# A change to a kernel

A Trainium2 kernel in raw Bass. Each change is traced through the code before it is run; then its result is given, and at the end why.

## The inputs

The reference program's inputs, by name, type and shape:

~~~text
L0_attn_x: float32 [1, 4096, 256]
L0_attn_ln_gamma: float32 [256]
L0_attn_ln_beta: float32 [256]
L0_attn_W_up: float32 [256, 256]
L0_attn_b_up: float32 [256]
L0_attn_conv_w: float32 [128, 1, 3]
L0_attn_conv_b: float32 [128]
L0_attn_W_delta: float32 [128, 128]
L0_attn_b_delta: float32 [128]
L0_attn_W_B: float32 [128, 64]
L0_attn_W_C: float32 [128, 64]
L0_attn_A_log: float32 [128, 64]
L0_attn_D: float32 [128]
L0_attn_W_down: float32 [128, 256]
L0_attn_b_down: float32 [256]
L0_ffn_gate: float32 [256, 8]
L0_ffn_experts_w1: float32 [8, 256, 1024]
L0_ffn_experts_w2: float32 [8, 1024, 256]
L0_ffn_experts_w3: float32 [8, 256, 1024]
~~~

## The kernel

This version passes the check below. Parts that the changes do not touch are left out, as marked.

~~~python
from contextlib import ExitStack
import numpy as np
import concourse.bass as bass
from concourse import mybir
P = 128
T, D, E, I, N = 4096, 256, 8, 1024, 64
NT = T // P
CH = 512
NC = T // CH
TC = CH // P
PAIRS = P // 2
QUADS = PAIRS // 4
PAIR_COUNT = NC * PAIRS
SLOT = 256
SH = SLOT // P
FULL = 2 * T // SLOT
# ... lines 17 to 24 stand in the diff
SETS = 4
YH_RING = 6
# ... lines 27 to 34 stand in the diff
PRODUCT_AT = {18: "delta", 21: "b", 24: "c"}
DOWN_AT = {6: 0, 8: 1}
# ... lines 37 to 52 left out
        elif at in DOWN_AT and c > 0:
# ... lines 54 to 65 left out
TURNS = [t for here in BY_PAIR for t in here]
# ... lines 67 to 74 left out
def mamba_and_experts(nc, x, gam, bet, w_up, b_up, conv_w, conv_b, w_dl, b_dl, w_b2, w_c2, a_log,
                      dvec, w_dn, b_dn, gate, w_all, c_ident, c_upper, c_pick, c_win, c_first,
                      c_start, c_token, out):
    with ExitStack() as ctx:
        def sb(name, shape, dt=F32):
# ... lines 80 to 91 stand in the diff
        wring = sb("wring", [P, KS, WROW])
        arena = sb("arena", [P, 24 * CH])
        stack = sb("stack", [P, 2, 2, CH], F32R)
        pick = sb("pick", [P, 2 * QUADS, P], F32R)
        tails = sb("tails", [P, 2, CH])
# ... lines 97 to 103 stand in the diff
        gt = sb("gt", [P, 2, SLOT])
        ue = sb("ue", [P, 2, SLOT])
        hid = sb("hid", [P, 4, SLOT])
        ident = sb("ident", [P, P])
# ... lines 108 to 110 left out
        wdn = sb("wdn", [P, D])
        vec = sb("vec", [P, 12])
        half = sb("half", [P, 5])
        bdn = sb("bdn", [P, D])
# ... lines 115 to 121 stand in the diff
        wup = hid[:, 0:2, :]
        upper, cpick = hid[:, 2, 0:P], hid[:, 2, P:P + 32]
        ones, first, start, token = (hid[:, 3, a:b] for a, b in ((0, P), (P, P + E), (P + E, P + E + TILES),
                                                                 (P + E + TILES, P + E + TILES + NT)))
        gsb = hid[:, 3, 2 * P - 2 * E:2 * P].rearrange("p (h e) -> p h e", h=2)
        w_in = ue[:, :, 0:P]
# ... lines 128 to 145 stand in the diff
            return rep[:, :, :].rearrange("p c t -> p (c t)")[:, c * (CH + 2) + at:c * (CH + 2) + at + CH]
        def cols(c):
            return slice(c * CH, (c + 1) * CH)
# ... lines 149 to 155 left out
        banks = [ctx.enter_context(nc.psum_tensor(f"bank{i}", [P, 512], F32)) for i in range(8)]
        a_bank, du_bank, y_bank = banks[0:2], banks[2:4], banks[4]
        gu_bank, o_bank = banks[5:7], banks[7]
# ... lines 159 to 171 stand in the diff
        s_stack = [sem("s_stack0"), sem("s_stack1")]
        s_dl = [sem(f"s_dl{i}") for i in range(D_RING)]
        s_tails, s_sel, s_exp, s_bm, s_scan = (sem(k) for k in ("s_tails", "s_sel", "s_exp", "s_bm", "s_scan"))
        s_carry, s_hc, s_red, s_gt2, s_gated = (sem(k) for k in ("s_carry", "s_hc", "s_red", "s_gt2", "s_gated"))
        s_dn, s_add, s_bias = (sem(k) for k in ("s_dn", "s_add", "s_bias"))
        s_w = [sem(f"s_w{i}") for i in range(KS)]
        s_xg, s_tr = sem("s_xg"), sem("s_tr")
        s_gu, s_xgT, s_th, s_gt, s_ue, s_hid = (sem(k) for k in ("s_gu", "s_xgT", "s_th", "s_gt", "s_ue", "s_hid"))
        s_o, s_oev = sem("s_o"), sem("s_oev")
        s_res = sem("s_res")
        s_ld = [sem(f"s_ld{k}") for k in range(SETS)]
        s_again = sem("s_again")
        s_st = [sem("s_st0"), sem("s_st1")]
        s_f, s_tf, s_mix, s_fin = (sem(k) for k in ("s_f", "s_tf", "s_mix", "s_fin"))
# ... lines 186 to 188 left out
        def ge(eng, s, n):
            if n > 0:
                eng.wait_ge(s, n)
        block = ctx.enter_context(nc.Block())
        @block.sync
        def _(sp):
            sp.dma_start(ident[:, :], c_ident).then_inc(s_first, 16)
# ... lines 196 to 202 stand in the diff
                             (wup, w_up.rearrange("(h p) c -> p h c", p=P)), (wdl[:, :], w_dl),
                             (w_in[:, 0, :], w_b2), (w_in[:, 1, :], w_c2), (wdn[:, :], w_dn),
                             (a_neg[:, :], a_log.rearrange("(c n) k -> n c k", c=2)),
                             (vec[:, 0:2], gam), (vec[:, 2:4], bet), (vec[:, 4:6], b_up),
# ... lines 207 to 216 stand in the diff
                for n, name in enumerate(("hi", "lo")):
                    sp.dma_start(parts_d[n, :, cols(c)], stage(name)).then_inc(s_partd, 16)
# ... lines 219 to 240 left out
            for s in range(PAIR_COUNT):
                c, at = s // PAIRS, s % PAIRS
                if at == TAILS_AT:
                    sp.wait_ge(s_lr, NC)
                    ge(sp, s_dn, 2 * c)
                    sp.dma_start(tails[:, :, :], tails_d[:, :, cols(c)]).then_inc(s_tails, 16)
                for name, cc, r in work_at(s):
                    if name == "store":
# ... lines 249 to 255 stand in the diff
                for turn, i, k in BY_PAIR[s]:
                    if turn == "step" and k == 0 and i:
# ... lines 258 to 269 left out
            sp.wait_ge(s_res, 16 * SH * TILES)
# ... lines 271 to 288 left out
        def _(pool):
            pool.wait_ge(s_mask, 2)
            pool.wait_ge(s_cst, 16 * CONSTS)
            chosen = cpick.rearrange("p (a c) -> p a c", c=2).unsqueeze(2).broadcast_to([P, QUADS, N, 2])
            for part in range(2):
# ... lines 294 to 310 stand in the diff
                    pool.wait_ge(s_bcev, 2 * c + 2)
                pool.wait_ge(s_scan, s + 1)
                ge(pool, s_red, (s - P_RING) // 4 + 1)
# ... lines 314 to 320 stand in the diff
                k = KS * i + kk
                pool.wait_ge(s_gt, k + 1)
                pool.wait_ge(s_ue, k + 1)
                ge(pool, s_o, k - 3)
                pool.tensor_tensor(hid[:, k % 4, :], gt[:, k % 2, :], ue[:, k % 2, :], ALU.mult).then_inc(s_hid, 1)
# ... lines 326 to 347 stand in the diff
            after_turns(BY_PAIR[PAIR_COUNT - 1])
            after_turns(BY_PAIR[PAIR_COUNT])
            scatter_results(TILES - 1)
            for c in range(NC):
                k = c % SETS
                pool.wait_ge(s_ld[k], 32 * (c // SETS + 1))
                pool.tensor_tensor(rows_of(4 * k), rows_of(4 * k), rows_of(4 * k + 2), ALU.add).then_inc(s_f, 1)
        @block.scalar
        def _(act):
            for q in range(4):
                act.wait_ge(s_stat, 8 * q + 3)
                act.activation(root[:, 8 * q:8 * q + 8], ve[:, 8 * q:8 * q + 8], ACT.Sqrt).then_inc(s_root, 1)
                for c in (2 * q, 2 * q + 1):
                    act.wait_ge(s_xtr, c + 1)
                    ge(act, s_logit, c - 1)
                    for h in range(2):
                        ins = act.activation(colsT[c % 2][:, h, :], banks[2 * (c % 2) + h][:, :], ACT.Copy)
                    ins.then_inc(s_xev, 1)
            act.wait_ge(s_stat, 35)
            act.activation(root2, ve2, ACT.Sqrt).then_inc(s_root, 1)
            act.wait_ge(s_cst, 16 * CONSTS)
            act.activation(a_neg[:, :], a_neg[:, :], ACT.Exp).then_inc(s_aneg, 1)
            act.wait_ge(s_stat, 40)
            act.wait_ge(s_setup, 1)
# ... lines 372 to 378 stand in the diff
                if c < 2:
                    act.wait_ge(s_logit, NC - 1 + c)
                ge(act, s_lr, c - 1)
                for h in range(2):
                    src = banks[h] if c == 0 else gu_bank[h]
                    ins = act.activation(colsT[c % 2][:, h, :], src[:, :], ACT.Identity,
                                         bias=vec[:, 2 + h:3 + h], scale=vec[:, h:h + 1])
                ins.then_inc(s_yev, 1)
            def evict_halves(c):
# ... lines 388 to 392 left out
                act.activation(b_rep[:, cols(c)], right[:, :], ACT.Identity, bias=half[:, 4:5], scale=0.5).then_inc(s_lrev, 1)
            def tanhs(c):
                act.wait_ge(s_cv, c + 1)
                act.activation(stage("thl"), stage("cv"), ACT.Tanh)
                act.activation(stage("thr"), b_rep[:, cols(c)], ACT.Tanh).then_inc(s_tanh, 1)
            def softplus(c, part):
                if part == 0:
                    act.wait_ge(s_dp, c + 1)
                    act.activation(stage("ex"), product_bank(c, "delta")[:, :], ACT.Abs, bias=vec[:, 10:11]).then_inc(s_sp, 1)
                elif part == 1:
                    act.wait_ge(s_sp, 3 * c + 1)
                    act.activation(stage("ex"), stage("ex"), ACT.Exp, scale=-1.0).then_inc(s_sp, 1)
# ... lines 405 to 407 left out
            def evict_b(c):
                act.wait_ge(s_bc, 2 * c + 1)
                act.wait_ge(s_ud, 2 * c + 1)
                act.activation(b_rep[:, cols(c)], product_bank(c, "b")[:, :], ACT.Copy).then_inc(s_bcev, 1)
            def evict_c(c):
                act.wait_ge(s_bc, 2 * c + 2)
                act.activation(of_chunk(c_rep, c, 2), product_bank(c, "c")[:, :], ACT.Copy).then_inc(s_bcev, 1)
            def load_delta(s):
                c, ch = s // PAIRS, 32 * (s % 4) + 2 * ((s % PAIRS) // 4)
                if s % PAIRS == 0:
                    act.wait_ge(s_partd, STORES * (c + 1))
# ... lines 419 to 429 stand in the diff
                               ).then_inc(s_xgT, 1)
            def tanh_and_up(i, kk):
                k, bank = KS * i + kk, bank_of(("step", i, kk))
                act.wait_ge(s_gu, k + 1)
                ge(act, s_gt, k)
                act.activation(th[:, :], bank[:, 0:SLOT], ACT.Tanh, scale=0.5).then_inc(s_th, 1)
                ge(act, s_hid, k - 1)
# ... lines 437 to 445 stand in the diff
                r, k = (4 * q) % H_RING, q % QUADS
                act.activation(carry[:, 4 * k:4 * k + 4], h_ring[:, r:r + 4, CH - 1], ACT.Copy).then_inc(s_carry, 1)
            def turns(here):
# ... lines 449 to 456 stand in the diff
                        evict_b(i)
                    elif turn == "c":
                        evict_c(i)
                    elif turn == "step":
# ... lines 461 to 471 left out
            act.wait_ge(s_rex, 1)
            act.activation(small(4, NT), small(3, NT), ACT.Exp).then_inc(s_rex2, 1)
# ... lines 474 to 481 left out
            act.wait_ge(s_table, 1)
            for s in range(D_RING - 1):
                load_delta(s)
            for s in range(PAIR_COUNT):
# ... lines 486 to 489 left out
                act.activation(a_bank[s % 2][:, :], dl_ring[:, s % D_RING, :], ACT.Exp,
                               scale=a_neg[:, s % PAIRS:s % PAIRS + 1]).then_inc(s_exp, 1)
# ... lines 492 to 495 left out
                for name, c, r in work_at(s):
                    if name == "tanh":
                        tanhs(c)
                    elif name == "log":
# ... lines 500 to 508 stand in the diff
            evict_out(TILES - 1)
            for c in range(NC):
# ... lines 511 to 528 stand in the diff
                n_st[0] += 1
                ins.then_inc(s_stat, 1)
                v.wait_ge(s_stat, n_st[0])
            def refine(rs, root, ve):
                stat_step(v.reciprocal(rs, root))
                stat_step(v.tensor_tensor(root, rs, rs, ALU.mult))
                stat_step(v.tensor_tensor(root, root, ve, ALU.mult))
                stat_step(v.tensor_scalar(root, root, -0.5, 1.5, ALU.mult, ALU.add))
                stat_step(v.tensor_tensor(rs, rs, root, ALU.mult))
            for q in range(4):
# ... lines 539 to 545 stand in the diff
                stat_step(ins)
                stat_step(v.tensor_scalar(ve[:, own], mv[:, own, 1], EPS, None, ALU.add))
# ... lines 548 to 554 stand in the diff
            stat_step(v.tensor_tensor(ve2, ve2, rs, ALU.mult))
            stat_step(v.tensor_scalar(ve2, ve2, EPS, None, ALU.add))
            v.wait_ge(s_mask, 1)
            v.tensor_tensor(mask[:, :], quarter[:, 0:2], quarter[:, 2:4], ALU.add).then_inc(s_mask, 1)
            v.wait_ge(s_cst, 16 * CONSTS)
# ... lines 560 to 563 left out
            v.tensor_scalar(half[:, 4:5], vec[:, 5:6], 0.5, None, ALU.mult).then_inc(s_setup, 1)
# ... lines 565 to 567 left out
            v.tensor_scalar(a_neg[:, :], a_neg[:, :], -1.0, None, ALU.mult).then_inc(s_setup, 1)
            def conv(c, tap):
                cv = stage("cv")
                if tap == 0:
                    ge(v, s_partd, STORES * c)
                    v.wait_ge(s_lrev, c + 1)
                    v.tensor_scalar(cv, of_chunk(c_rep, c, 2), half[:, 2:3], half[:, 3:4], ALU.mult, ALU.add).then_inc(s_cvs, 1)
                else:
                    v.wait_ge(s_cvs, 2 * c + tap)
                    v.scalar_tensor_tensor(out=cv, in0=of_chunk(c_rep, c, 2 - tap), scalar=half[:, 2 - tap:3 - tap],
                                           in1=cv, op0=ALU.mult, op1=ALU.add).then_inc(s_cvs if tap == 1 else s_cv, 1)
            def silu(c, part):
                if part == 0:
                    v.wait_ge(s_tanh, c + 1)
                    v.scalar_tensor_tensor(out=stage("u"), in0=stage("thl"), scalar=1.0, in1=stage("cv"),
                                           op0=ALU.add, op1=ALU.mult).then_inc(s_u, 1)
                elif part == 1:
                    v.scalar_tensor_tensor(out=stage("sr"), in0=stage("thr"), scalar=1.0, in1=b_rep[:, cols(c)],
                                           op0=ALU.add, op1=ALU.mult).then_inc(s_ud, 1)
                else:
                    v.wait_ge(s_u, c + 1)
                    v.wait_ge(s_ud, 2 * c + 1)
                    v.scalar_tensor_tensor(out=stage("ud"), in0=stage("u"), scalar=vec[:, 11:12], in1=stage("sr"),
                                           op0=ALU.mult, op1=ALU.mult).then_inc(s_ud, 1)
# ... lines 592 to 595 left out
            def split(c, part):
# ... lines 597 to 599 left out
                if part == 0:
                    v.wait_ge(s_sp, 3 * c + 3)
                    v.tensor_scalar(wm, stage("ex"), 1.0, -1.0, ALU.add, ALU.add).then_inc(s_dlt, 1)
# ... lines 603 to 622 left out
            def link(ins):
                n_rt[0] += 1
                ins.then_inc(s_rt, 1)
                v.wait_ge(s_rt, n_rt[0])
            v.wait_ge(s_logit, NC)
            def ne(a):
                return a.rearrange("p (n e) -> p n e", e=E)
# ... lines 630 to 632 left out
            m1, m2, den = small(2, NT), ring[:, 17, 32:64], ring[:, 17, 64:96]
# ... lines 634 to 645 left out
            v.tensor_tensor(apart, m2, m1, ALU.subtract).then_inc(s_rex, 1)
            v.tensor_tensor(msk.rearrange("p (e n) -> p n e", n=NT), ne(hot1), ne(hot2), ALU.add).then_inc(s_cnt, 1)
# ... lines 648 to 650 left out
            incl, excl, slotf, tmp = small(8), small(9), small(10), small(1)
            iv, xv, sv = (a.rearrange("p (e n) -> p e n", n=NT) for a in (incl, excl, slotf))
            cnt, pad, ends, shift, need = (ring[:, 17, 96 + 8 * k:104 + 8 * k] for k in range(5))
            v.wait_ge(s_cnt, 2)
            v.wait_ge(s_ones, 1)
# ... lines 656 to 664 left out
            link(v.tensor_tensor_scan(out=ends, data0=ones[:, 0:E], data1=pad, initial=0.0, op0=ALU.mult, op1=ALU.add))
            link(v.tensor_tensor(shift, ends, pad, ALU.subtract))
            link(v.tensor_tensor(shift, shift, xv[:, :, 0], ALU.subtract))
            link(v.tensor_tensor(slotf, excl, banks[7][:, 0:256], ALU.add))
# ... lines 669 to 690 stand in the diff
                                 ends.unsqueeze(1).broadcast_to([P, TILES, E]), ALU.is_ge))
            link(v.tensor_reduce(te2, tl, AX.X, ALU.add))
            link(v.tensor_scalar(new, te2, float(E), None, ALU.is_lt))
            link(v.tensor_copy(live_i[:, :], new))
# ... lines 695 to 698 left out
            v.tensor_copy(new_i[:, :], new).then_inc(s_table, 1)
            v.wait_ge(s_table, 1)
            def mult(s):
                c = s // PAIRS
                if s % PAIRS == 0:
                    v.wait_ge(s_bcev, 2 * c + 1)
                v.wait_ge(s_sel, s + 1)
                ge(v, s_scan, s - B_RING + 1)
                v.tensor_tensor(b_ring[:, s % B_RING, :], du_bank[s % 2][:, :], b_rep[:, cols(c)], ALU.mult).then_inc(s_bm, 1)
            def scan(s):
# ... lines 709 to 713 left out
                v.tensor_tensor_scan(out=h_ring[:, s % H_RING, :], data0=a_bank[s % 2][:, :],
                                     data1=b_ring[:, s % B_RING, :], initial=carry[:, q:q + 1],
                                     op0=ALU.mult, op1=ALU.add).then_inc(s_scan, 1)
            def gates(here):
                for turn, i, kk in here:
                    if turn == "step":
# ... lines 720 to 723 left out
                        v.scalar_tensor_tensor(out=gt[:, k % 2, :], in0=th[:, :], scalar=1.0,
                                               in1=bank_of((turn, i, kk))[:, 0:SLOT], op0=ALU.add, op1=ALU.mult).then_inc(s_gt, 1)
            def gate_chunk(c):
                v.wait_ge(s_red, QUADS * (c + 1))
                v.wait_ge(s_tails, 16 * (c + 1))
                v.tensor_tensor(gated, y_bank[:, :], tails[:, 0, :], ALU.mult).then_inc(s_gt2, 1)
                v.wait_ge(s_gt2, c + 1)
                v.tensor_tensor(gated, gated, tails[:, 1, :], ALU.add).then_inc(s_gated, 1)
            def add_rows(c, h):
                v.wait_ge(s_dn, 2 * c + h + 1)
                v.wait_ge(s_bias, c + 1)
                rows = xn[:, c * TC + 2 * h:c * TC + 2 * h + 2, 0:D]
                v.tensor_tensor(rows, rows, bank_of(("down", c, h))[:, :].rearrange("p (n c) -> p n c", c=D), ALU.add
                                ).then_inc(s_add, 1)
            for s in range(PAIR_COUNT):
                mult(s)
# ... lines 740 to 745 stand in the diff
                if c and at - 2 in DOWN_AT:
                    add_rows(c - 1, DOWN_AT[at - 2])
# ... lines 748 to 764 left out
            for c in range(NC):
                tf, mix = rows_of(TANH_AT[c % 2]), rows_of(4 * (c % SETS))
                v.wait_ge(s_tf, c + 1)
                v.scalar_tensor_tensor(out=tf, in0=tf, scalar=1.0, in1=mix, op0=ALU.add, op1=ALU.mult).then_inc(s_mix, 1)
                v.wait_ge(s_mix, 2 * c + 1)
                v.scalar_tensor_tensor(out=tf, in0=tf, scalar=0.5, in1=xn[:, c * TC:(c + 1) * TC, 0:D],
                                       op0=ALU.mult, op1=ALU.mult).then_inc(s_mix, 1)
                v.wait_ge(s_mix, 2 * c + 2)
                ge(v, s_st[c % 2], 16 * (c // 2))
                v.tensor_tensor(rows_of(OUT_AT[c % 2]), tf, x_again[c], ALU.add).then_inc(s_fin, 1)
        @block.tensor
        def _(pe):
            pe.wait_ge(s_first, 16 * 3)
            def transpose_chunk(src, n0, pair):
                for h in range(2):
                    for n in range(TC):
                        ins = pe.transpose(pair[h][:, n * P:(n + 1) * P], src[:, n0 + n, h * P:(h + 1) * P], ident[:, :])
                return ins
            def logits(c):
                pe.wait_ge(s_xev, c + 1)
                for n in range(TC):
                    for h in range(2):
                        ins = pe.matmul(banks[6][:, (c * TC + n) * E:(c * TC + n + 1) * E], colsT[c % 2][:, h, n * P:(n + 1) * P],
                                        gsb[:, h, :], start=(h == 0), stop=(h == 1))
                ins.then_inc(s_logit, 1)
            for c in range(NC):
                pe.wait_ge(s_norm1, c + 1)
                ge(pe, s_xev, c - 1)
                transpose_chunk(xn, c * TC, banks[2 * (c % 2):2 * (c % 2) + 2]).then_inc(s_xtr, 1)
# ... lines 794 to 796 left out
            def transpose_y(c):
# ... lines 798 to 800 left out
                elif c == 1:
                    pe.wait_ge(s_rt, 1)
                else:
                    pe.wait_ge(s_lrev, c)
                transpose_chunk(yh, (c % YH_RING) * TC, banks[0:2] if c == 0 else gu_bank).then_inc(s_ytr, 1)
            def left_right(c):
                pe.wait_ge(s_yev, c + 1)
                if c == 1:
                    pe.wait_ge(s_slot, 1)
                ge(pe, s_lrev, c)
                for m, bank in enumerate((banks[2], banks[3]) if c == 0 else (o_bank, gu_bank[0])):
                    for h in range(2):
                        ins = pe.matmul(bank[:, :], wup[:, h, m * P:(m + 1) * P], colsT[c % 2][:, h, :],
                                        start=(h == 0), stop=(h == 1))
                ins.then_inc(s_lr, 1)
            def product(c, kind):
# ... lines 817 to 819 left out
                pe.matmul(product_bank(c, kind)[:, :], w, stage("u"), start=True, stop=True).then_inc(s_dp if kind == "delta" else s_bc, 1)
            pe.wait_ge(s_cst, 16 * CONSTS)
            transpose_y(0)
            left_right(0)
            pe.wait_ge(s_cnt, 1)
            pe.wait_ge(s_ones, 1)
            pe.matmul(banks[7][:, 0:256], upper, small(7), start=True, stop=True)
            pe.matmul(banks[7][:, 256:512], ones[:, :], small(7), start=True, stop=True).then_inc(s_cnt, 1)
            transpose_y(1)
            pe.wait_ge(s_setup, 2)
# ... lines 830 to 835 stand in the diff
            def if_live(tile, products, bank, done):
                if tile < FULL:
# ... lines 838 to 843 left out
                with pe.Else():
                    pe.matmul(bank[:, 0:2], ident[:, :], ident[:, 0:2], start=True, stop=True).then_inc(done, 1)
# ... lines 846 to 853 stand in the diff
                                    p_ring[:, (4 * q + g) % P_RING, :], start=(i == 0), stop=(i == QUADS - 1),
                                    skip_group_check=True)
                ins.then_inc(s_red, 1)
            def down(c, h):
                pe.wait_ge(s_gated, c + 1)
                for n in range(2):
                    ins = pe.matmul(bank_of(("down", c, h))[:, n * D:(n + 1) * D], gated[:, (2 * h + n) * P:(2 * h + n + 1) * P],
                                    wdn[:, :], start=True, stop=True)
                ins.then_inc(s_dn, 1)
            def expert_out(k):
# ... lines 864 to 867 left out
                def products():
                    for s in range(SH):
                        ins = pe.matmul(o_bank[:, s * D:(s + 1) * D], hid[:, k % 4, s * P:(s + 1) * P],
# ... lines 871 to 874 left out
            def transpose_rows(i):
                bank = bank_of(("rows", i, 0))
                pe.wait_ge(s_xg, 32 * (i + 1))
                def products():
                    for h in range(2):
                        for s in range(SH):
                            ins = pe.transpose(bank[:, h * SLOT + s * P:h * SLOT + (s + 1) * P],
# ... lines 882 to 884 left out
            def gate_and_up(i, kk):
# ... lines 886 to 889 left out
                def products():
                    for m in range(2):
                        for h in range(2):
                            ins = pe.matmul(bank[:, m * SLOT:(m + 1) * SLOT], wring[:, kk, (2 * m + h) * P:(2 * m + h + 1) * P],
                                            xgT[:, i % 2, h, :], start=(h == 0), stop=(h == 1))
                    return ins
                if_live(i, products, bank, s_gu)
            def spread(s):
# ... lines 898 to 903 stand in the diff
            def bank_free(n):
# ... lines 905 to 907 left out
                kind, t, k = TURNS[n - 2]
# ... lines 909 to 916 left out
                else:
                    pe.wait_ge(s_bcev, 2 * t + 1 + "bc".index(kind))
            def turns(here):
                for turn in here:
                    kind, t, k = turn
# ... lines 922 to 930 left out
                    else:
                        product(t, kind)
            spread(0)
# ... lines 934 to 939 stand in the diff
                    transpose_y(s // 2 + 2)
# ... lines 941 to 979 left out
~~~

## The check

Each version is built for the chip and then run in the instruction-level simulator with its race detector on. The run must end, and the outputs must be finite and agree with the reference within bounds. A version can fail by a data race, a semaphore race, a deadlock, NaN or inf, wrong values, a read of memory that it has not written, or a refusal by the build. The simulator fills memory that was never written with NaN and refuses most reads of bytes that still belong to an earlier tile.

## Change 1, to the kernel above

~~~diff
--- before.py
+++ after.py
@@ -17,8 +17,11 @@
 TILES = FULL + E - 1
 KS = I // P
 WROW = 2 * 2 * P + D
-ROW = D + 2
-PADS = SH
+BLOCKS = 2 * NT
+HALVES = TILES * SH
+BATCH = 4
+BATCHES = BLOCKS // BATCH
+EARLY = 8
 TR = 4
 LAG = 3
 H_RING, P_RING, B_RING, D_RING = 8, 8, 2, 4
@@ -27,8 +30,8 @@
 EPS = 1e-5
 F32, F32R, I32, U32 = mybir.dt.float32, mybir.dt.float32r, mybir.dt.int32, mybir.dt.uint32
 ALU, ACT, AX = mybir.AluOpType, mybir.ActivationFunctionType, mybir.AxisListType
-SCATTERS_FIRST = 6
-MOE_FIRST = 62
+MOE_FIRST = 16
+PLACED_AT = 6
 MOE_LIVE, LIVE_TILES = 484, 35
 WORK_AT = dict(conv=11, tanh=15, silu=16, clip=19, log=20, split=23, store=32, stack=36)
 WORK_PARTS = dict(conv=3, silu=3, log=2, split=7)
@@ -80,12 +83,12 @@
             return ctx.enter_context(nc.sbuf_tensor(name, shape, dt))
         def sem(name):
             return ctx.enter_context(nc.semaphore(name))
-        x_sorted = nc.dram_tensor("x_sorted", [TILES * SLOT, ROW], F32).ap()
-        results = nc.dram_tensor("results", [2 * T + PADS * P, D], F32).ap()
+        xn_d = nc.dram_tensor("xn_d", [T, D], F32).ap()
+        results = nc.dram_tensor("results", [2 * T + P, D], F32).ap()
         delta_d = nc.dram_tensor("delta_d", [P, T], F32).ap()
         parts_d = nc.dram_tensor("parts_d", [2, P, T], F32).ap()
         tails_d = nc.dram_tensor("tails_d", [P, 2, T], F32).ap()
-        xn = sb("xn", [P, NT, ROW])
+        xn = sb("xn", [P, NT, D])
         b_rep = sb("b_rep", [P, T])
         c_rep = sb("c_rep", [P, NC, CH + 2])
         spare = sb("spare", [P, 7, CH])
@@ -97,7 +100,13 @@
         carry = sb("carry", [P, PAIRS])
         a_neg = sb("a_neg", [P, PAIRS])
         xg = sb("xg", [P, SH, D])
-        goal = sb("goal", [P, TILES, SH, 2])
+        dest = sb("dest", [P, HALVES], U32)
+        source = sb("source", [P, HALVES], U32)
+        weight = sb("weight", [P, HALVES])
+        place = sb("place", [P, HALVES])
+        iota = sb("iota", [P, P])
+        halves = sb("halves", [P, HALVES])
+        beyond = sb("beyond", [P, 1])
         xgT = sb("xgT", [P, 2, 2, SLOT])
         o_sb = sb("o_sb", [P, SH, D])
         th = sb("th", [P, SLOT])
@@ -115,7 +124,7 @@
         mask = sb("mask", [P, 2])
         quarter = sb("quarter", [P, 4])
         rs2 = sb("rs2", [P, NT])
-        route = sb("route", [P, 6, NT])
+        route = sb("route", [P, 8, NT])
         row_i = sb("row_i", [P, TILES], I32)
         new_i = sb("new_i", [P, TILES], I32)
         live_i = sb("live_i", [P, TILES], I32)
@@ -128,18 +137,25 @@
         yh = wring[:, :, :].rearrange("p k c -> p (k c)").rearrange("p (n c) -> p n c", c=D)
         gated = tails[:, 0, :]
         colsT = (xgT[:, :, :, :].rearrange("p a h t -> p a (h t)"), tails)
-        prob, slot_i, dest_i = (route[:, 2 * k:2 * k + 2, :] for k in range(3))
-        slot_i, dest_i = slot_i.bitcast(U32), dest_i.bitcast(U32)
+        prob, slot_hi, slot_lo, goal = (route[:, 2 * k:2 * k + 2, :] for k in range(4))
         ring = arena[:, :].rearrange("p (r t) -> p r t", t=CH)
         h_ring, p_ring = ring[:, 0:H_RING, :], ring[:, H_RING:H_RING + P_RING, :]
         b_ring = ring[:, H_RING + P_RING:H_RING + P_RING + B_RING, :]
         dl_ring = ring[:, H_RING + P_RING + B_RING:H_RING + P_RING + B_RING + D_RING, :]
-        pad_rows = arena[:, 0:PADS * ROW].rearrange("p (v c) -> p v c", c=ROW)
         stat = ring[:, 14, 0:6 * NT].rearrange("p (n k) -> p n k", k=6)
         mv = ring[:, 14, 192:192 + 2 * NT].rearrange("p (n k) -> p n k", k=2)
         rs, ve, root, ve2, root2 = (ring[:, 14, 256 + NT * k:256 + NT * (k + 1)] for k in range(5))
         def small(k, n=NT * E):
             return ring[:, 16 + k // 2, (k % 2) * 256:(k % 2) * 256 + n]
+        def columns(b):
+            return (xg, o_sb)[b % 2][:, :, :].rearrange("p s c -> p (s c)").rearrange("p (n c) -> p n c", c=P)
+        def hots(b):
+            home = ring[:, 22:24, :].rearrange("p a t -> p (a t)") if b % 2 == 0 else b_rep[:, T - 2 * CH:T]
+            return home[:, 0:BATCH * 2 * HALVES].rearrange("p (n a h) -> p n a h", n=BATCH, a=2)
+        def blocks(rep, b):
+            return rep[:, b // (NT // BATCH), (b * BATCH) % NT:(b * BATCH) % NT + BATCH]
+        def batches_at(s):
+            return range(EARLY + 2 * s, min(EARLY + 2 * s + 2, BATCHES))
         def stage(name):
             return spare[:, dict(cv=0, dlt=0, thl=1, ud=1, thr=2, sr=2, u=3, hi=3, ex=4, ln=5, lo=5, wm=6, du=6)[name], :]
         def of_chunk(rep, c, at):
@@ -159,13 +175,14 @@
         def bank_of(turn):
             return gu_bank[NUMBER[turn] % 2]
         def product_bank(c, kind):
-            return bank_of((kind, c, 0)) if c else banks[dict(delta=0, b=1, c=4)[kind]]
+            return bank_of((kind, c, 0)) if c else banks[dict(delta=0, b=1, c=2)[kind]]
         s_x = [sem(f"s_x{i}") for i in range(4)]
-        s_first, s_cst, s_pad, s_ones, s_pre, s_mask, s_pick = (sem(k) for k in ("s_first", "s_cst", "s_pad", "s_ones", "s_pre", "s_mask", "s_pick"))
+        s_first, s_cst, s_ones, s_mask, s_pick, s_xst = (sem(k) for k in ("s_first", "s_cst", "s_ones", "s_mask", "s_pick", "s_xst"))
         s_setup, s_aneg, s_norm1, s_yh, s_stat, s_root = (sem(k) for k in ("s_setup", "s_aneg", "s_norm1", "s_yh", "s_stat", "s_root"))
         s_xtr, s_xev, s_ytr, s_yev = (sem(k) for k in ("s_xtr", "s_xev", "s_ytr", "s_yev"))
         s_lr, s_lrev, s_logit = (sem(k) for k in ("s_lr", "s_lrev", "s_logit"))
-        s_rt, s_rex, s_rex2, s_cnt, s_slot, s_table, s_scat, s_meta = (sem(k) for k in ("s_rt", "s_rex", "s_rex2", "s_cnt", "s_slot", "s_table", "s_scat", "s_meta"))
+        s_rt, s_rex, s_rex2, s_cnt, s_slot, s_table = (sem(k) for k in ("s_rt", "s_rex", "s_rex2", "s_cnt", "s_slot", "s_table"))
+        s_val, s_hot, s_perm, s_placed = (sem(k) for k in ("s_val", "s_hot", "s_perm", "s_placed"))
         s_cvs, s_cv, s_tanh, s_u, s_ud = (sem(k) for k in ("s_cvs", "s_cv", "s_tanh", "s_u", "s_ud"))
         s_dp, s_bc, s_bcev, s_sp, s_dlt = (sem(k) for k in ("s_dp", "s_bc", "s_bcev", "s_sp", "s_dlt"))
         s_partd = sem("s_partd")
@@ -196,7 +213,7 @@
             sp.dma_start(gsb[:, :, :], gate.rearrange("(h p) e -> p h e", p=P)).then_inc(s_first, 16)
             sp.dma_start(token[:, :], c_token).then_inc(s_first, 16)
             for q in range(4):
-                sp.dma_start(xn[:, 8 * q:8 * q + 8, 0:D],
+                sp.dma_start(xn[:, 8 * q:8 * q + 8, :],
                              x[0, 1024 * q:1024 * q + 1024, :].rearrange("(n p) c -> p n c", p=P)).then_inc(s_x[q], 16)
             for dst, src in ((cpick, c_pick), (upper, c_upper), (win[:, :], c_win.rearrange("(c n) w -> n c w", c=2)),
                              (first[:, :], c_first), (start[:, :], c_start),
@@ -207,10 +224,10 @@
                              (vec[:, 6:9], conv_w), (vec[:, 9:10], conv_b), (vec[:, 10:11], b_dl),
                              (vec[:, 11:12], dvec), (bdn[:, :], b_dn.partition_broadcast(P))):
                 sp.dma_start(dst, src).then_inc(s_cst, 16)
-            sp.wait_ge(s_pad, 2)
-            for k in range(PADS):
-                sp.dma_start(x_sorted.rearrange("(q v p) c -> v p q c", p=P, v=PADS)[k],
-                             pad_rows[:, k, :].unsqueeze(1).broadcast_to([P, TILES * SH // PADS, ROW])).then_inc(s_pre, 16)
+            for q in range(4):
+                sp.wait_ge(s_norm1, 2 * q + 2)
+                sp.dma_start(xn_d[1024 * q:1024 * q + 1024, :].rearrange("(n p) c -> p n c", p=P),
+                             xn[:, 8 * q:8 * q + 8, :]).then_inc(s_xst, 16)
             def store_parts(c):
                 sp.wait_ge(s_dlt, (c + 1) * KD)
                 sp.dma_start(delta_d[:, cols(c)], stage("dlt")).then_inc(s_partd, 16)
@@ -249,7 +266,7 @@
                         store_parts(cc)
                     elif name == "stack":
                         load_stack(cc)
-                if s == MOE_FIRST - 8:
+                if s == MOE_FIRST - 3:
                     sp.wait_ge(s_ytr, NC)
                     sp.wait_ge(s_table, 1)
                     load_weights(0)
@@ -294,17 +311,19 @@
                 ins = pool.tensor_scalar(pick[:, part * QUADS:(part + 1) * QUADS, :].rearrange("p a (n c) -> p a n c", c=2),
                                          chosen, mask[:, part:part + 1], None, ALU.mult)
             ins.then_inc(s_pick, 1)
-            pool.wait_ge(s_slot, 1)
-            pool.wait_ge(s_pre, 16 * PADS)
-            def scatter_x(j):
-                k, n = j // NT, j % NT
-                if j == NT:
-                    pool.wait_ge(s_scat, 16 * NT)
-                    pool.tensor_copy(xn[:, :, D].bitcast(U32), dest_i[:, 1, :])
-                    pool.tensor_copy(xn[:, :, D + 1], prob[:, 1, :]).then_inc(s_meta, 1)
-                    pool.wait_ge(s_meta, 1)
-                pool.indirect_dma_start(x_sorted, bass.IndirectOffsetOnAxis(slot_i[:, k, n:n + 1], 0),
-                                        xn[:, n, :], None).then_inc(s_scat, 16)
+            def values_of_halves(b):
+                pool.wait_ge(s_hot, 2 * b + 1)
+                shape = [P, BATCH, HALVES]
+                goals, weights = hots(b)[:, :, 0, :], hots(b)[:, :, 1, :]
+                pool.tensor_tensor(goals, weights, blocks(goal, b).unsqueeze(2).broadcast_to(shape), ALU.mult).then_inc(s_val, 1)
+                pool.wait_ge(s_val, 2 * b + 1)
+                pool.tensor_tensor(weights, weights, blocks(prob, b).unsqueeze(2).broadcast_to(shape), ALU.mult).then_inc(s_val, 1)
+            def gather_rows(i):
+                ge(pool, s_tr, i)
+                for s in range(SH):
+                    n = SH * i + s
+                    pool.indirect_dma_start(xg[:, s, :], None, xn_d,
+                                            bass.IndirectOffsetOnAxis(source[:, n:n + 1], 0)).then_inc(s_xg, 16)
             def state_by_c(s):
                 c = s // PAIRS
                 if s % PAIRS == 0:
@@ -314,7 +333,7 @@
                 pool.tensor_tensor(p_ring[:, s % P_RING, :], h_ring[:, s % H_RING, :], of_chunk(c_rep, c, 2),
                                    ALU.mult).then_inc(s_hc, 1)
             def bias_rows(c):
-                pool.wait_ge(s_scat, 16 * 2 * NT)
+                pool.wait_ge(s_xst, 16 * 4)
                 rows = xn[:, c * TC:(c + 1) * TC, 0:D]
                 pool.tensor_tensor(rows, rows, bdn[:, :].unsqueeze(1).broadcast_to([P, TC, D]), ALU.add).then_inc(s_bias, 1)
             def hidden(i, kk):
@@ -326,22 +345,29 @@
             def scatter_results(i):
                 pool.wait_ge(s_oev, i + 1)
                 for s in range(SH):
-                    pool.indirect_dma_start(results, bass.IndirectOffsetOnAxis(goal[:, i, s, 0:1].bitcast(U32), 0),
+                    pool.indirect_dma_start(results, bass.IndirectOffsetOnAxis(dest[:, SH * i + s:SH * i + s + 1], 0),
                                             o_sb[:, s, :], None).then_inc(s_res, 16)
             def after_turns(here):
                 for turn, i, k in here:
-                    if turn == "step":
+                    if turn == "rows" and i + 1 < TILES:
+                        gather_rows(i + 1)
+                    elif turn == "step":
                         hidden(i, k)
                         if k == LAG and i:
                             scatter_results(i - 1)
-            for j in range(SCATTERS_FIRST):
-                scatter_x(j)
+            pool.wait_ge(s_slot, 1)
+            for b in range(EARLY):
+                values_of_halves(b)
             for s in range(PAIR_COUNT):
                 if s:
                     state_by_c(s - 1)
                     after_turns(BY_PAIR[s - 1])
-                if s + SCATTERS_FIRST < 2 * NT:
-                    scatter_x(s + SCATTERS_FIRST)
+                for b in batches_at(s):
+                    values_of_halves(b)
+                if s == MOE_FIRST - 4:
+                    pool.wait_ge(s_placed, 4)
+                    pool.wait_ge(s_xst, 16 * 4)
+                    gather_rows(0)
                 if s % PAIRS == BIAS_AT:
                     bias_rows(s // PAIRS)
             state_by_c(PAIR_COUNT - 1)
@@ -372,7 +398,7 @@
             def scale_rows(c):
                 ge(act, s_ytr, c - YH_RING + 1)
                 for n in range(c * TC, (c + 1) * TC):
-                    ins = act.activation(yh[:, n % (YH_RING * TC), :], xn[:, n, 0:D], ACT.Identity, scale=rs2[:, n:n + 1])
+                    ins = act.activation(yh[:, n % (YH_RING * TC), :], xn[:, n, :], ACT.Identity, scale=rs2[:, n:n + 1])
                 ins.then_inc(s_yh, 1)
             def evict_columns(c):
                 act.wait_ge(s_ytr, c + 1)
@@ -419,11 +445,6 @@
                 ge(act, s_exp, s - D_RING + 1)
                 act.dma_start(dl_ring[:, s % D_RING, :], delta_d[ch:ch + 2, cols(c)].unsqueeze(0).broadcast_to([N, 2, CH])
                               ).then_inc(s_dl[s % D_RING], 16)
-            def load_rows(i):
-                ge(act, s_tr, i)
-                rows = slice(i * SLOT, (i + 1) * SLOT)
-                act.dma_start(xg[:, :, :], x_sorted[rows, 0:D].rearrange("(s p) c -> p s c", p=P)).then_inc(s_xg, 16)
-                act.dma_start(goal[:, i, :, :], x_sorted[rows, D:ROW].rearrange("(s p) c -> p s c", p=P)).then_inc(s_xg, 16)
             def evict_rows(i):
                 act.wait_ge(s_tr, i + 1)
                 act.activation(xgT[:, i % 2, :, :].rearrange("p h t -> p (h t)"), bank_of(("rows", i, 0))[:, :], ACT.Copy
@@ -437,9 +458,12 @@
                 act.activation(ue[:, k % 2, :], bank[:, SLOT:2 * SLOT], ACT.Copy).then_inc(s_ue, 1)
             def evict_out(i):
                 act.wait_ge(s_o, KS * (i + 1))
+                if i == 0:
+                    act.wait_ge(s_placed, 4)
                 ge(act, s_res, 16 * SH * i)
                 for s in range(SH):
-                    ins = act.activation(o_sb[:, s, :], o_bank[:, s * D:(s + 1) * D], ACT.Identity, scale=goal[:, i, s, 1:2])
+                    ins = act.activation(o_sb[:, s, :], o_bank[:, s * D:(s + 1) * D], ACT.Identity,
+                                         scale=weight[:, SH * i + s:SH * i + s + 1])
                 ins.then_inc(s_oev, 1)
             def save_carry(q):
                 act.wait_ge(s_scan, 4 * q + 4)
@@ -449,8 +473,6 @@
                 for turn, i, k in here:
                     if turn == "rows":
                         evict_rows(i)
-                        if i + 1 < TILES:
-                            load_rows(i + 1)
                     elif turn == "delta":
                         softplus(i, 0)
                     elif turn == "b":
@@ -500,9 +522,6 @@
                         softplus(c, 1 + r)
                 if s % 4 == 1 and s >= 5:
                     save_carry((s - 5) // 4)
-                if s == MOE_FIRST - 2:
-                    act.wait_ge(s_scat, 16 * 2 * NT)
-                    load_rows(0)
                 turns(BY_PAIR[s])
             save_carry(PAIR_COUNT // 4 - 1)
             turns(BY_PAIR[PAIR_COUNT])
@@ -511,18 +530,15 @@
                 act.wait_ge(s_f, c + 1)
                 ge(act, s_fin, c - 1)
                 act.activation(rows_of(TANH_AT[c % 2]), rows_of(4 * (c % SETS)), ACT.Tanh, scale=0.5).then_inc(s_tf, 1)
-            act.wait_ge(s_xg, 32 * TILES)
         @block.vector
         def _(v):
-            v.memset(pad_rows, 0.0).then_inc(s_pad, 1)
             v.memset(ones[:, :], 1.0).then_inc(s_ones, 1)
             v.memset(carry[:, :], 0.0)
             v.memset(c_rep[:, 0, 0:2], 0.0)
             v.wait_ge(s_first, 16 * 3)
-            v.wait_ge(s_pad, 1)
-            for k in range(PADS):
-                ins = v.tensor_scalar(pad_rows[:, k, D:D + 1].bitcast(U32), token[:, 0:1], float(2 * T + k * P), None, ALU.add)
-            ins.then_inc(s_pad, 1)
+            v.wait_ge(s_ones, 1)
+            v.tensor_tensor_scan(out=iota[:, :], data0=ones[:, :], data1=ones[:, :], initial=-1.0, op0=ALU.mult, op1=ALU.add)
+            v.tensor_scalar(beyond[:, :], token[:, 0:1], float(2 * T + 1), None, ALU.add)
             v.tensor_reduce(quarter[:, :], ident[:, :].rearrange("p (r k) -> p r k", k=32), AX.X, ALU.max).then_inc(s_mask, 1)
             n_st = [0]
             def stat_step(ins):
@@ -539,7 +555,7 @@
                 own = slice(8 * q, 8 * q + 8)
                 v.wait_ge(s_x[q], 16)
                 for n in range(8 * q, 8 * q + 8):
-                    ins = v.bn_stats(stat[:, n, :], xn[:, n, 0:D])
+                    ins = v.bn_stats(stat[:, n, :], xn[:, n, :])
                 stat_step(ins)
                 for n in range(8 * q, 8 * q + 8):
                     ins = v.bn_aggr(mv[:, n, :], stat[:, n, :])
@@ -548,7 +564,7 @@
                 v.wait_ge(s_root, q + 1)
                 refine(rs[:, own], root[:, own], ve[:, own])
                 for n in range(8 * q, 8 * q + 8):
-                    ins = v.tensor_scalar(xn[:, n, 0:D], xn[:, n, 0:D], mv[:, n, 0:1], rs[:, n:n + 1], ALU.subtract, ALU.mult)
+                    ins = v.tensor_scalar(xn[:, n, :], xn[:, n, :], mv[:, n, 0:1], rs[:, n:n + 1], ALU.subtract, ALU.mult)
                     if n % TC == TC - 1:
                         ins.then_inc(s_norm1, 1)
             stat_step(v.tensor_tensor(ve2, mv[:, :, 1], rs, ALU.mult))
@@ -669,22 +685,49 @@
             link(v.tensor_tensor(sv, sv, shift.unsqueeze(2).broadcast_to([P, E, NT]), ALU.add))
             for part in range(3):
                 silu(0, part)
+            for half_tile in range(SH):
+                v.tensor_scalar(halves[:, :].rearrange("p (t h) -> p t h", h=SH)[:, :, half_tile], start[:, :],
+                                float(P * half_tile), None, ALU.add)
             for k, hot in enumerate((hot1, hot2)):
                 link(v.tensor_tensor(ne(tmp), ne(hot), slotf.rearrange("p (e n) -> p n e", n=NT), ALU.mult))
-                link(v.tensor_reduce(den, ne(tmp), AX.X, ALU.add))
-                link(v.tensor_copy(slot_i[:, k, :], den))
+                link(v.tensor_reduce(slot_hi[:, k, :], ne(tmp), AX.X, ALU.add))
+            whole = ring[:, 17, 320:320 + 2 * NT].rearrange("p (k n) -> p k n", k=2).bitcast(U32)
+            link(v.tensor_copy(whole, slot_hi))
+            link(v.tensor_scalar(whole, whole, P - 1, None, ALU.bitwise_and))
+            link(v.tensor_copy(slot_lo, whole))
+            link(v.tensor_tensor(slot_hi, slot_hi, slot_lo, ALU.subtract))
             v.wait_ge(s_rex2, 1)
             link(v.tensor_scalar(den, ratio, 1.0, None, ALU.add))
             link(v.reciprocal(den, den))
             link(v.tensor_scalar(prob[:, 0, :], den, 0.5, None, ALU.mult))
             v.tensor_tensor(prob[:, 1, :], prob[:, 0, :], ratio, ALU.mult)
             for k in range(2):
-                v.tensor_scalar(dest_i[:, k, :], token[:, :], float(k * T), None, ALU.add)
-            v.tensor_scalar(xn[:, :, D].bitcast(U32), token[:, :], 0.0, None, ALU.add)
-            v.tensor_copy(xn[:, :, D + 1], prob[:, 0, :]).then_inc(s_slot, 1)
+                ins = v.tensor_scalar(goal[:, k, :], token[:, :], float(k * T + 1), None, ALU.add)
+            ins.then_inc(s_slot, 1)
             clip(0)
             for part in range(7):
                 split(0, part)
+            def one_hots(b):
+                v.wait_ge(s_slot, 1)
+                ge(v, s_perm, b - 1)
+                v.tensor_tensor(hots(b)[:, :, 1, :], blocks(slot_hi, b).unsqueeze(2).broadcast_to([P, BATCH, HALVES]),
+                                halves[:, :].unsqueeze(1).broadcast_to([P, BATCH, HALVES]), ALU.is_equal).then_inc(s_hot, 1)
+                v.tensor_tensor(columns(b), blocks(slot_lo, b).unsqueeze(2).broadcast_to([P, BATCH, P]),
+                                iota[:, :].unsqueeze(1).broadcast_to([P, BATCH, P]), ALU.is_equal).then_inc(s_hot, 1)
+            def placed():
+                goals, weights = y_bank[:, 0:HALVES], y_bank[:, HALVES:2 * HALVES]
+                v.wait_ge(s_perm, BATCHES)
+                v.tensor_scalar(place[:, :], goals, 0.5, beyond[:, :], ALU.is_lt, ALU.mult).then_inc(s_placed, 1)
+                v.tensor_copy(weight[:, :], weights)
+                v.wait_ge(s_placed, 1)
+                v.scalar_tensor_tensor(out=place[:, :], in0=goals, scalar=-1.0, in1=place[:, :],
+                                       op0=ALU.add, op1=ALU.add).then_inc(s_placed, 1)
+                v.wait_ge(s_placed, 2)
+                v.tensor_copy(dest[:, :], place[:, :]).then_inc(s_placed, 1)
+                v.wait_ge(s_placed, 3)
+                v.tensor_scalar(source[:, :], dest[:, :], T - 1, None, ALU.bitwise_and).then_inc(s_placed, 1)
+            for b in range(EARLY):
+                one_hots(b)
             tl = ring[:, 16, 0:TILES * E].rearrange("p (t e) -> p t e", e=E)
             te2, new = ring[:, 16, 400:400 + TILES], ring[:, 16, 450:450 + TILES]
             link(v.tensor_tensor(tl, start[:, :].unsqueeze(2).broadcast_to([P, TILES, E]),
@@ -740,6 +783,10 @@
                 if s:
                     scan(s - 1)
                     gates(BY_PAIR[s - 1])
+                for b in batches_at(s):
+                    one_hots(b)
+                if s == PLACED_AT:
+                    placed()
                 c, at = s // PAIRS, s % PAIRS
                 if c and at == 5:
                     gate_chunk(c - 1)
@@ -830,6 +877,16 @@
             pe.wait_ge(s_lrev, 1)
             for kind in ("delta", "b", "c"):
                 product(0, kind)
+            def place_batch(b):
+                pe.wait_ge(s_hot, 2 * b + 2)
+                pe.wait_ge(s_val, 2 * b + 2)
+                for n in range(BATCH):
+                    ins = pe.matmul(y_bank[:, 0:2 * HALVES], columns(b)[:, n, :],
+                                    hots(b)[:, n, :, :].rearrange("p a h -> p (a h)"),
+                                    start=(b == 0 and n == 0), stop=(b == BATCHES - 1 and n == BATCH - 1))
+                ins.then_inc(s_perm, 1)
+            for b in range(EARLY):
+                place_batch(b)
             pe.wait_ge(s_pick, 1)
             pe.wait_ge(s_table, 1)
             live = {}
@@ -846,8 +903,9 @@
             def reduce_quad(q):
                 i = q % QUADS
                 pe.wait_ge(s_hc, 4 * q + 4)
+                if q == 0:
+                    pe.wait_ge(s_placed, 2)
                 if i == 0:
-                    pe.wait_ge(s_bcev, 2)
                     ge(pe, s_gt2, q // QUADS)
                 for g in range(4):
                     ins = pe.matmul(y_bank[32 * g:32 * g + 32, :], win[:, 30 - 2 * i:62 - 2 * i],
@@ -898,6 +956,7 @@
                 c, g, i16 = s // PAIRS, s % 4, (s % PAIRS) // 4
                 if s % PAIRS == 0:
                     pe.wait_ge(s_stack[c % 2], 32 * (c // 2 + 1))
+                    pe.wait_ge(s_bcev, 2)
                 ge(pe, s_bm, s - 1)
                 pe.matmul(du_bank[s % 2][:, :], pick[:, QUADS * (g % 2) + i16, :], stack[:, c % 2, g // 2, :],
                           start=True, stop=True).then_inc(s_sel, 1)
@@ -934,6 +993,8 @@
             for s in range(PAIR_COUNT):
                 if s + 1 < PAIR_COUNT:
                     spread(s + 1)
+                for b in batches_at(s):
+                    place_batch(b)
                 if s % 2 == 0 and s <= 2 * (NC - 2):
                     left_right(s // 2 + 1)
                 if s % 2 == 1 and s <= 2 * (NC - 2) - 1:
~~~

### Trace

1. Hunks in order.
 - Constants: ROW and PADS go; BLOCKS=64, HALVES=78, BATCH=4, BATCHES=16, EARLY=8. MOE_FIRST goes from 62 to 16; PLACED_AT=6.
 - DRAM: `x_sorted` becomes `xn_d`; `results` shrinks from 2T+256 to 2T+128 rows.
 - SBUF: `goal` goes; `dest`, `source`, `weight`, `place`, `iota`, `halves`, `beyond` arrive; `route` has 8 rows.
 - Views: `columns` on xg/o_sb, `hots` on ring rows 22-23 or b_rep chunks 6-7.
 - `product_bank`: chunk 0 "c" moves from bank 4 to bank 2.
 - Semaphores: s_pad, s_pre, s_scat, s_meta go; s_xst, s_val, s_hot, s_perm, s_placed arrive.
 - sync: stores xn_d; weight load at MOE_FIRST-3.
 - pool: `values_of_halves`, `gather_rows`, scatter by `dest`, `bias_rows` wait.
 - scalar: `load_rows` removed; scale from `weight`.
 - vector: iota, beyond, slot split, `one_hots`, `placed`.
 - tensor: `place_batch` into y_bank; waits in `reduce_quad` and `spread`.

2. Space. Removed: goal 624 and xn 256 bytes. Added: four 312-byte tables 1248, iota 512, halves 312, beyond 4, route 256. Net +1452. The visible tensors sum to about 206600 bytes, and three hidden lines (108-110) hold small weights. At 512 bytes each the sum would be near 208100, against about 208 KiB, as the Trainium skill's SBUF page gives it. The total cannot be formed exactly; nothing printed exceeds the limit.

3. Batch arithmetic. `batches_at(0)` is 8,9; s=1: 10,11; s=3: 14,15; s=4: range(16,16), empty. `hots` needs 4*156=624 of 1024 columns; `columns` needs 4*128=512, exactly xg. `blocks(rep,15)` is rep[:,1,28:32]. All fit.

4. Buffer reuse. `one_hots(b)` waits `s_perm >= b-1`; batch b-2 raises it to b-1, so both homes are free. Pool waits `s_hot` 2b+1, then its own `s_val` 2b+1 before rewriting weights in place; PE waits 2b+2 on both. Closed by `pe.wait_ge(s_val, 2 * b + 2)`.

5. Do the borrowed homes collide? xg: `gather_rows(0)` waits `s_placed` 4, after `s_perm` 16. o_sb: `evict_out(0)` waits the same. b_rep chunks 6-7: `left_right(6)` is issued at PE s=10, after place_batch(15) at s=3, and matmuls complete in program order, so an eviction that waits for it is later (its waits are left out). Rows 22-23 lie beyond the four rings (8+8+2+4=22).

6. Banks. Chunk 0 "c" in bank 2: `left_right(0)` filled it, and PE waits `s_lrev` 1 before products. `spread(0)` rewrites bank 2 and now waits `s_bcev` 2. y_bank: one accumulation over 64 matmuls, start on the first only, M=128, N=156, fp32. No other matmul enters bank 4 until `reduce_quad(0)`, which waits `s_placed` 2; that increment follows both reads of goals and the weight copy on the FIFO vector queue. Closed.

7. Is there a cycle? Vector one_hots(2..7) before `s_table` needs `s_perm` up to 6. PE's early place_batch precedes its `s_table` wait, and pool's early values need only `s_slot`. In the loop, vector s=1 wants s_perm 10, from place(9) at PE s=0. Pool s=1 waits scan(0), which vector issues at s=1 before its one_hots. `placed()` at vector s=6 follows mult(6), which needs spread(6) from PE s=5, so `reduce_quad(0)` must follow spread(6). Its call site is left out; the first p_ring reuse, state_by_c(8), leaves room. No cycle is visible.

8. Slot arithmetic. slot_lo = slot & 127, slot_hi = slot - slot_lo; halves[2t+h] = start[t]+128h. The copy to U32, the bitwise and, and the copy back each pass through `link`. Columns 320:384 of ring row 17 miss m1, den, cnt and ratio. iota and beyond precede the `s_mask` increment that vector later waits on; halves precedes a `link`. Legal operands: pool's tensors are all SBUF; vector takes one PSUM input at a time.

9. Place values. A live slot gives goals = kT+token+1, so dest = kT+token and source = token, matching `(n p)` rows of xn_d. An empty slot gives goals 0, so place = -1 + (p+2T+1) = 8192+p, source = p, weight 0. Row 8319 is the last of 8320, inside bounds.

10. xn_d ordering. The stores wait `s_norm1` 2q+2, matching two increments per q; gather waits s_xst 64. bias_rows(0) rewrites xn after s_xst 64, while `scale_rows(0)` also reads it: pool's earlier `s_scan` wait leads through vector and `s_sel` to PE after transpose_y(0). Ordered.

11. Earlier MOE start. `load_weights(0)` at s=13 waits `s_ytr` 8, and transpose_y(7) comes at PE s=11. wup (in hid) is last read by left_right(7) at s=12; xgT by left_right(6). Rows start at 17, after them on PE. `w_in` in ue was already overwritten before chunk 2's products when MOE_FIRST was 62; product's operand line is left out.

12. Gather chain. Pool issues gather(i+1) after rows i and `s_tr` i+1; PE waits 32*(i+1), two increments of 16 per tile. Pool issues it before that tile's hidden steps, so rows i+1 cannot wait on a later pool instruction. Closed.

13. Scatter. Each tile issues
 `pool.indirect_dma_start(results, ... dest[:, SH * i + s:SH * i + s + 1] ...)`
 for s=0 and s=1 with no wait between. Do the two share rows? The old pad rows were `float(2 * T + k * P)` for k=0,1, picked by half, so half 0 used 8192..8319 and half 1 used 8320..8447. Now `beyond` has no half term: empty partition p of either half writes 8192+p.

14. Do such tiles occur? 39 tiles hold 9984 slots for 8192 entries, so 1792 are empty. LIVE_TILES=35 points to about four dead tiles; in each, both halves write all of rows 8192..8319. A live tile with fewer than 128 entries shares rows as well. `scatter_results` is not conditional.

15. Does anything order the pair? Across tiles, `ge(act, s_res, 16 * SH * i)` holds evict_out(i), then s_oev holds the next scatter. Inside a tile only queue order remains. The Trainium skill's DMA page says that nothing orders DMAs across the 16 engines and that sharing a queue is no substitute for the completion semaphore. These are two unordered writes of the same DRAM bytes. The values are both zero products and the rows are not part of the result, so values do not suffer.

16. Weighing. Buffer homes, banks, counts and index arithmetic hold where printed. The one fault found is the write-write overlap in `results` padding rows, met when a tile's two halves both have an empty slot on one partition, nearly certain with dead tiles. How the detector sees indirect rows is not printed; the old scatters were equally unordered and passed on distinct rows, which suits a row-exact detector but also one that ignores such writes. The forecast is a data race, with real room for a pass.

Verdict before the run: it fails with a data race (chance of passing: 44 in 100).

### Result

The version failed with a data race.

~~~text
RaceCondition: Single-core race (core 0)
WRITE(results) without proper synchronization with prior op WRITE(results) that updates s_res to 144, but this WRITE only waited on s_res >= 128. Both are SDMA packets (numbered per (queue, engine) ring, over the whole run, in the order their producers registered them): prior is packet #22 on SWDGE queue 0 (qPoolDynamic) engine 0; current is packet #23 on SWDGE queue 0 (qPoolDynamic) engine 0: same ring (engine 0), but no packet from #22 up to (not including) #23 carries DMB or WB, and a bit on the later packet itself orders nothing before it. Remedy: DMB or WB on the earlier packet (or one be [cut]
Prior Instruction I-4718 :  PL DMACopy out=[dt.float32@results_set:[[256, 8320], [1, 256]]] in=[dt.float32@o_sb_set:[[512, 128], [1, 256]], dt.uint32@dest_set+8:[[78, 128], [1, 1]], R[Pool_last_index_4716]] queue=qPoolDynamic mode=Copy oob_is_err=True cce_op=AluOpType.bypass single_packet=False ant_dge_precooked=False  update:S[s_res]+=16
Current Instruction I-4721 :  PL DMACopy out=[dt.float32@results_set:[[256, 8320], [1, 256]]] in=[dt.float32@o_sb_set+256:[[512, 128], [1, 256]], dt.uint32@dest_set+9:[[78, 128], [1, 1]], R[Pool_last_index_4719]] queue=qPoolDynamic mode=Copy oob_is_err=True cce_op=AluOpType.bypass single_packet=False ant_dge_precooked=False  update:S[s_res]+=16
~~~

## Trying a fix

Step 13 found this. `dest_set+8` and `dest_set+9` are the two halves of tile 4: `evict_out(4)` waited for `s_res` 128, and the prior scatter, I-4718, raises it to 144 with I-4721 unordered behind it. `beyond` needs one set of rows per half.

~~~diff
--- before.py
+++ after.py
@@ -85,5 +85,5 @@
             return ctx.enter_context(nc.semaphore(name))
         xn_d = nc.dram_tensor("xn_d", [T, D], F32).ap()
-        results = nc.dram_tensor("results", [2 * T + P, D], F32).ap()
+        results = nc.dram_tensor("results", [2 * T + SH * P, D], F32).ap()
         delta_d = nc.dram_tensor("delta_d", [P, T], F32).ap()
         parts_d = nc.dram_tensor("parts_d", [2, P, T], F32).ap()
@@ -107,5 +107,5 @@
         iota = sb("iota", [P, P])
         halves = sb("halves", [P, HALVES])
-        beyond = sb("beyond", [P, 1])
+        beyond = sb("beyond", [P, SH])
         xgT = sb("xgT", [P, 2, 2, SLOT])
         o_sb = sb("o_sb", [P, SH, D])
@@ -539,5 +539,6 @@
             v.wait_ge(s_ones, 1)
             v.tensor_tensor_scan(out=iota[:, :], data0=ones[:, :], data1=ones[:, :], initial=-1.0, op0=ALU.mult, op1=ALU.add)
-            v.tensor_scalar(beyond[:, :], token[:, 0:1], float(2 * T + 1), None, ALU.add)
+            for k in range(SH):
+                v.tensor_scalar(beyond[:, k:k + 1], token[:, 0:1], float(2 * T + k * P + 1), None, ALU.add)
             v.tensor_reduce(quarter[:, :], ident[:, :].rearrange("p (r k) -> p r k", k=32), AX.X, ALU.max).then_inc(s_mask, 1)
             n_st = [0]
@@ -718,5 +719,9 @@
                 goals, weights = y_bank[:, 0:HALVES], y_bank[:, HALVES:2 * HALVES]
                 v.wait_ge(s_perm, BATCHES)
-                v.tensor_scalar(place[:, :], goals, 0.5, beyond[:, :], ALU.is_lt, ALU.mult).then_inc(s_placed, 1)
+                for k in range(SH):
+                    ins = v.tensor_scalar(place[:, :].rearrange("p (t h) -> p t h", h=SH)[:, :, k],
+                                          goals.rearrange("p (t h) -> p t h", h=SH)[:, :, k],
+                                          0.5, beyond[:, k:k + 1], ALU.is_lt, ALU.mult)
+                ins.then_inc(s_placed, 1)
                 v.tensor_copy(weight[:, :], weights)
                 v.wait_ge(s_placed, 1)
~~~

Empty slots of half 0 now go to rows 8192 to 8319 and those of half 1 to 8320 to 8447, the last of 8448, so a tile's two scatters share no row; between tiles `s_res` orders them. `source` stays below T through the mask. `s_placed` keeps its counts, and `beyond` grows by 4 bytes. The pairs of tiles 0 to 3 drew no report, which suits a check by rows. The main risk is a fault in the later part of the run. Chance of passing: 80 in 100.

The patched version passed the check.

The run confirms the patch, which was not run on a chip: it cures the fault, since the two scatters of a tile now have disjoint padding rows. It gives up no overlap, only 128 more rows of `results`, 4 more bytes of `beyond` and two more vector instructions, one that fills `beyond` and one in `placed`. The cause's "`beyond` needs one set of rows per half" is too narrow: a wait on `s_res` between the halves in `scatter_results` would also order them.

## Why change 1 failed

The Trainium skill's DMA page decides it: one queue does not order two DMAs that write the same bytes, and a wait on the first one's completion semaphore does. Within one ring, too, a write after an earlier write is not ordered. Before the change, `float(2 * T + k * P)` gave each half its own padding rows.

On a chip the order is equally open, but both writers store products with weight 0 into rows past 2T. The output is therefore likely unharmed; the lines that read `results` are left out.

The trace in hindsight. Steps 13 to 15 decided it. One clause is false: step 7 says the pool's early values need only `s_slot`, but `values_of_halves` also waits on `s_hot`, as step 4 says. No cycle follows, because on `s_perm` `one_hots(b)` waits only for batch b-2. Recounted: net growth 1452 bytes, 1792 empty slots, last row 8319, transpose_y(7) at s=11 and left_right(7) at s=12 all hold.

Step 16 left open whether the detector sees indirect rows. It does, and it appears to go by exact rows: the like pairs of tiles 0 to 3 were not reported, and the patched version passed with the same two unordered scatters on distinct rows. The pair met first is step 14's second case, a live tile with fewer than 128 entries, ahead of any dead tile: 8192 entries need at least 32 live tiles, so tile 4 is live. The build also settles the space total of step 2.

Steps 5, 7 and 11 rested partly on left-out lines, and step 14's count of dead tiles on `LIVE_TILES`. The pass of the patched version bears out that they hide no second fault that the check sees.

To carry over. When a change recomputes the target rows of indirect scatters, check that every two scatters that no wait orders have distinct target rows, padding rows included, even if the values written there are zero and never used.
